# A change to a kernel

A Trainium2 kernel in raw Bass. Each change is traced through the code before it is run; then its result is given, and at the end why.

## The inputs

From the reference program:

~~~python
kernel_name = 'mk_recurrent_d2_jaxref_r8_5fe01c'
~~~

The reference program's inputs, by name, type and shape:

~~~text
L0_attn_x: float32 [32, 256, 128]
L0_attn_time_decay: float32 [128, 1]
L0_attn_time_first: float32 [128, 1]
L0_attn_time_mix: float32 [1, 1, 128]
L0_attn_Wk: float32 [128, 128]
L0_attn_Wv: float32 [128, 128]
L0_attn_Wr: float32 [128, 128]
L0_attn_Wo: float32 [128, 128]
L0_ffn_k0: bool [256, 512]
L0_ffn_k1: bool [512, 512]
L0_ffn_k2: bool [512, 128]
L0_ffn_s0: float32 []
L0_ffn_s1: float32 []
L0_ffn_s2: float32 []
L1_attn_W_in: float32 [128, 512]
L1_attn_conv_w: float32 [256, 1, 4]
L1_attn_conv_b: float32 [256]
L1_attn_W_x: float32 [256, 288]
L1_attn_W_dt: float32 [16, 256]
L1_attn_b_dt: float32 [256]
L1_attn_W_out: float32 [256, 128]
L1_ffn_shared_up: float32 [2, 64, 128]
L1_ffn_shared_down: float32 [2, 128, 64]
L1_ffn_routed_up: float32 [16, 64, 128]
L1_ffn_routed_down: float32 [16, 128, 64]
L1_ffn_router_w: float32 [16, 128]
~~~

## The kernel

This version passes the check below. Parts that the changes do not touch are left out, as marked.

~~~python
from contextlib import ExitStack
import math
import concourse.bass as bass
from concourse import mybir
ALU = mybir.AluOpType
ACT = mybir.ActivationFunctionType
AX = mybir.AxisListType
F32 = mybir.dt.float32
F16 = mybir.dt.float16
BF16 = mybir.dt.bfloat16
U8 = mybir.dt.uint8
P = 128
EPS = 1e-5
ARENA = 25 * 1024
WK_EPS = 1e-9
K_CAP = 60.0
SP_CAP = 30.0
XS = 2.0 ** 11
W0S = 2.0 ** -4
W1S = 2.0 ** -9
FS = 4.0 * 2.0 ** 2
ZS = 2.0 ** -21
SEM_NAMES = """
# ... lines 24 to 33 left out
def build(nc, A, out):
    B, T, C = A["L0_attn_x"].shape
    SEQ = 512 // T
    N = SEQ * T
    J = N // P
    G = B * T // N
    F = A["L0_ffn_k0"].shape[1]
    FC = F // P
    POOLED = 2
    DI = A["L1_attn_W_in"].shape[1] // 2
    IC = DI // P
    DS = A["L1_attn_W_dt"].shape[0]
    TAPS = A["L1_attn_conv_w"].shape[2]
    NR, E, _ = A["L1_ffn_routed_up"].shape
    NS = A["L1_ffn_shared_up"].shape[0]
    TOP_K = 4
    UC = (NS + NR) * E // P
    RC = NR * E // P
    assert G % 2 == 0
    GP = 3
    GV = RC - GP
    I_IN, I_UP, I_RW, I_WX, I_DT, I_CW, I_CB = range(7)
    NSC = 7
    XC_S, C_FAC, B_FAC, D_FAC = range(4)
    x_d = A["L0_attn_x"].rearrange("b t c -> (b t) c").rearrange("(g p j) c -> g p (j c)", p=P, j=J)
    out_d = out.rearrange("b t c -> (b t) c").rearrange("(g p j) c -> g p (j c)", p=P, j=J)
    with ExitStack() as ctx:
        def sb(name, shape, dt=F32):
            return ctx.enter_context(nc.sbuf_tensor(name, shape, dt))
        sem = {n: ctx.enter_context(nc.semaphore(n)) for n in SEM_NAMES}
        bank = [ctx.enter_context(nc.psum_tensor(f"bank{i}", [P, 512], F32)) for i in range(8)]
# ... lines 65 to 97 left out
        upH = sb("upH", [P, UC * P], F16)
        upL = sb("upL", [P, UC * P], F16)
        rwH = sb("rwH", [P, NR], F16)
        rwL = sb("rwL", [P, NR], F16)
        w_inH = sb("w_inH", [P, 2 * DI], F16)
        w_inL = sb("w_inL", [P, 2 * DI], F16)
        amax = sb("amax", [P, NSC])
        pow2 = sb("pow2", [P, NSC])
        wsc = sb("wsc", [P, NSC])
        inv = sb("inv", [P, NSC])
        xinv = sb("xinv", [P, 3])
        bnd = sb("bnd", [P, 2])
        fac = sb("fac", [P, 4])
        cws = sb("cws", [P, IC, TAPS])
        dnT = sb("dnT", [P, UC * P])
        wcH = sb("wcH", [P, IC, DI], F16)
        wcL = sb("wcL", [P, IC, DI], F16)
        wbs = sb("wbs", [P, IC])
        s1 = sb("s1", [P, IC, DS + 1])
        s1W = sb("s1W", [P, IC, P], F16)
        s2W = sb("s2W", [P, DI], F16)
        s2B = sb("s2B", [P, P], F16)
        st = sb("st", [P, J, 6])
        mv = sb("mv", [P, J, 2])
        ve = sb("ve", [P, J])
        rstd = sb("rstd", [P, J])
        xn = sb("xn", [P, J, P])
        xh = sb("xh", [P, N], F16)
        xl = sb("xl", [P, N], F16)
        thf = sb("thf", [P, N])
        gp = sb("gp", [P, N])
        sg = sb("sg", [P, N])
        prev = sb("prev", [P, SEQ, T])
        Pk = sb("Pk", [P, SEQ, T + 1])
        Pv = sb("Pv", [P, SEQ, T + 1])
        pe_ = sb("pe_", [P, J, NR + TOP_K])
        arena = sb("arena", [P, ARENA])
        used = {0: 0, 1: 0}
        def tile(layer, shape, dt=F32):
            size = math.prod(shape[1:]) * (2 if dt in (F16, BF16) else 4) // 4
            flat = arena[0:shape[0], used[layer]:used[layer] + size]
            used[layer] += size
            flat = flat if dt == F32 else flat.bitcast(dt)
            names = "abcd"[:len(shape) - 1]
            if len(names) == 1:
                return flat
            return flat.rearrange(f"p ({' '.join(names)}) -> p {' '.join(names)}", **dict(zip(names, shape[1:])))
        xm = tile(0, [P, N])
        ek = tile(0, [P, N])
# ... lines 147 to 182 left out
        H = tile(1, [P, IC, N])
# ... lines 184 to 211 left out
        WQ_ALL, WA_ALL, WK_ALL, WB_ALL = (16 * len(w) for w in (loads_q, loads_a, loads_k, loads_b))
# ... lines 213 to 218 left out
        UB, NB = len(up_b), len(up_b) + len(dn_b)
        assert len(up_b[-1]) == 2 and len(dn_b[-1]) == 1
        b_T, b_K, b_V, b_RX, b_Z0, b_Z1, b_S, b_F = bank
        q_T, q_Q, _, _, _, _, q_S, q_F = bank
        q_D = (bank[2], bank[3])
        q_U = (bank[4], bank[5])
        b_Z = ((b_K, b_V, b_Z0, b_Z1), (b_Z0, b_Z1, b_Z0, b_Z1))
        block = ctx.enter_context(nc.Block())
        def after(eng, semaphore, value):
            if not (isinstance(value, int) and value <= 0):
                eng.wait_ge(semaphore, value)
        def has(n):
            return not isinstance(n, int) or 0 <= n < G
        def at_most(n):
            return min(n, G) if isinstance(n, int) else n
        def bodies(eng, body, between={}):
            def peeled(n):
                body(n)
                if n in between:
                    between[n]()
            for n in range(3):
                peeled(n)
            with eng.Fori(3, G - 1) as n:
                body(n)
            for n in range(G - 1, G + 2):
                peeled(n)
        def paired(eng, body):
            for n in range(3):
                body(n, n % 2)
            with eng.Fori(0, (G - 4) // 2) as i:
                body(2 * i + 3, 1)
                body(2 * i + 4, 0)
            for n in range(G - 1, G + 2):
                body(n, n % 2)
        TAP_ORDER = ((0, 0), (0, 1), (1, 0), (0, 2), (1, 1), (1, 2))
        CONV_AT = {kt: i + 1 for i, kt in enumerate(TAP_ORDER)}
        CONV_DONE = [CONV_AT[k, TAPS - 2] for k in range(IC)]
        def xs_of(n):
            return x_all[:, bass.ds(n * N, N)]
        def seqs(ap):
            return ap.rearrange("p (s t) -> p s t", s=SEQ)
        @block.sync
        def _(sp):
            sp.dma_start(xs_of(0), x_d[0]).then_inc(sem["x_loaded"], 16)
            for dst, src in loads_q:
                sp.dma_start(dst, src).then_inc(sem["wq_loaded"], 16)
            sp.wait_ge(sem["x_loaded"], 16)
            sp.dma_start(xs_of(1), x_d[1]).then_inc(sem["x_loaded"], 16)
            sp.wait_ge(sem["rank_clear"], 2)
            for dst, src in loads_b:
                sp.dma_start(dst, src, allow_slow_non_contiguous=dst.shape[1] == IC).then_inc(sem["wb_loaded"], 16)
            with sp.Fori(2, G) as n:
                sp.wait_ge(sem["x_loaded"], n * 16)
                sp.dma_start(xs_of(n), x_d[bass.ds(n, 1)].rearrange("g p f -> (g p) f")).then_inc(sem["x_loaded"], 16)
            def store(n):
                sp.wait_ge(sem["b_out"], n + 1)
                dst = out_d[n] if isinstance(n, int) else out_d[bass.ds(n, 1)].rearrange("g p f -> (g p) f")
                sp.dma_start(dst, xs_of(n)).then_inc(sem["stored"], 16)
            for n in range(3):
                store(n)
            with sp.Fori(3, G) as n:
                store(n)
            sp.wait_ge(sem["stored"], 16 * G)
        @block.gpsimd
        def _(pool):
# ... lines 284 to 293 left out
            def normalise_step(n, ph, step):
# ... lines 295 to 299 left out
                elif step == 1:
                    after(pool, sem[ph + "xnT"], n)
                    g.tensor_tensor(xn[:, :, :], xs_of(n).rearrange("p (j c) -> p j c", j=J),
                                    mv[:, :, 0:1].to_broadcast([P, J, P]), ALU.subtract).then_inc(sem[ph + "centred"], 1)
                else:
                    pool.wait_ge(sem[ph + "rstd"], n + 1)
# ... lines 306 to 308 left out
            def normalise(n, ph):
                for step in range(3):
                    normalise_step(n, ph, step)
# ... lines 312 to 325 left out
            def layer0(n):
                f, m = n, n - 1
                if has(m):
                    for j in range(POOLED):
                        pool.wait_ge(sem["a_hi1"], FC * m + j + 1)
                        g.tensor_tensor(hl[:, 1, j, :], relu[:, j, :], hh[:, 1, j, :], ALU.subtract).then_inc(sem["a_low"], 1)
                    pool.wait_ge(sem["a_rec"], m + 1)
                    pool.wait_ge(sem["a_ysr"], m + 1)
# ... lines 334 to 347 left out
            def spread_of_rows(n):
                pool.wait_ge(sem["b_stat"], n + 1)
                g.tensor_tensor(ve[:, :], mv[:, :, 1], epsc[:, :], ALU.add).then_inc(sem["b_vareps"], 1)
                pool.wait_ge(sem["b_vareps"], n + 1)
                g.tensor_tensor(rstd[:, :], ve[:, :], neghalf[:, :], ALU.pow).then_inc(sem["b_rstd"], 1)
            def constants():
                pool.wait_ge(sem["absmax_ready"], NSC)
                g.partition_all_reduce(amax[:, :], amax[:, :], P, bass.bass_isa.ReduceOp.max).then_inc(sem["absmax_all"], 1)
            bodies(pool, layer0, {1: constants, G - 1: lambda: spread_of_rows(0)})
            def spread_gates(n):
                wide = [P, J, NR, P // NR]
                pool.wait_ge(sem["b_gt"], n + 1)
                pool.wait_ge(sem["b_rs"], n + 1)
                after(pool, sem["b_gtT"], n)
                g.tensor_tensor(gx[:, :, :, :], gt[:, :, :].unsqueeze(3).to_broadcast(wide),
                                rs[:, :].unsqueeze(2).unsqueeze(3).to_broadcast(wide), ALU.mult).then_inc(sem["b_gx"], 1)
            def layer1(n):
                f, m = n, n - 1
                if has(m):
                    for c in range(GV, RC):
                        pool.wait_ge(sem["b_act"], UC * m + c + 2)
                        after(pool, sem["b_down"], UC * m)
                        pool.wait_ge(sem["b_gate"], m + 1)
                        g.tensor_tensor(prod[:, c, :], act[:, c + 1, :], gate[:, :], ALU.mult).then_inc(sem["b_actp"], 1)
                if has(f) and has(f + 1):
                    spread_of_rows(f + 1)
                if has(f):
                    spread_gates(f)
                if has(m):
                    for k in range(IC):
                        pool.wait_ge(sem["b_cr"], IC * m + k + 1)
                        pool.wait_ge(sem["b_scan"], IC * m + k + 1)
                        after(pool, sem["b_s"], m)
                        g.tensor_tensor(yb[:, k, :], H[:, k, :], cr[:, k, :], ALU.mult).then_inc(sem["b_y"], 1)
            bodies(pool, layer1)
        @block.scalar
        def _(actv):
# ... lines 385 to 390 left out
            actv.wait_ge(sem["chan_ready"], 1)
            a.activation(tch[:, 1:2], tch[:, 0:1], ACT.Exp, scale=-1.0).then_inc(sem["chan_ready"], 1)
            a.activation(tch[:, 2:3], chan[:, 1:2], ACT.Exp).then_inc(sem["chan_ready"], 1)
            actv.wait_ge(sem["mix_ready"], 1)
            def high(layer, n, j):
                actv.wait_ge(sem[("a_z0", "a_z1")[layer]], FC * n + j + 1)
                if layer:
                    after(actv, sem["a_f"], n)
                src = b_Z[layer][j][:, :]
                if layer and j < POOLED:
                    after(actv, sem["a_low"], POOLED * n)
                    a.activation(relu[:, j, :], src, ACT.Relu).then_inc(sem["a_relu"], 1)
                    actv.wait_ge(sem["a_relu"], POOLED * n + j + 1)
                    src = relu[:, j, :]
                a.activation(hh[:, layer, j, :], src, ACT.Relu).then_inc(sem[("a_hi0", "a_hi1")[layer]], 1)
            def layer0(n):
                f, m = n, n - 1
                if has(f):
                    actv.wait_ge(sem["a_xnT"], f + 1)
                    after(actv, sem["a_xm"], f)
                    a.activation(prev[:, :, 1:T], seqs(b_T[:, :])[:, :, 0:T - 1], ACT.Copy,
                                 scale=tch[:, 3:4]).then_inc(sem["a_prev"], 1)
                    after(actv, sem["a_z0"], FC * f)
                    a.activation(xh[:, :], b_T[:, :], ACT.Copy, scale=XS).then_inc(sem["a_xh"], 1)
                if has(m):
                    high(1, m, 0)
# ... lines 417 to 423 left out
                if has(f):
                    actv.wait_ge(sem["a_ekm"], f + 1)
                    after(actv, sem["a_wk"], f)
                    a.activation(wkc[:, :], ekm[:, :], ACT.Copy, scale=tch[:, 2:3], bias=WK_EPS).then_inc(sem["a_wkc"], 1)
                if has(m):
                    high(1, m, 3)
                if has(f):
                    actv.wait_ge(sem["a_kv"], f + 1)
                    after(actv, sem["a_wkv"], f)
                    a.activation(kvc[:, :], kv[:, :], ACT.Copy, scale=tch[:, 2:3]).then_inc(sem["a_kvc"], 1)
                    actv.wait_ge(sem["a_r"], f + 1)
                    a.activation(thr[:, :], b_RX[:, :], ACT.Tanh, scale=0.5).then_inc(sem["a_thr"], 1)
                    high(0, f, 0)
                    actv.wait_ge(sem["a_thr"], f + 1)
                    after(actv, sem["a_ysr"], f)
                    a.activation(sr[:, :], thr[:, :], ACT.Copy, scale=0.5, bias=0.5).then_inc(sem["a_sr"], 1)
                    high(0, f, 1)
                    high(0, f, 2)
                    high(0, f, 3)
                if has(m):
                    actv.wait_ge(sem["a_f"], m + 1)
                    after(actv, sem["a_gp"], m)
                    if isinstance(m, int) and m == 0:
                        actv.wait_ge(sem["const_done"], 1)
                    a.activation(thf[:, :], b_F[:, :], ACT.Tanh, scale=c3[:, 2:3]).then_inc(sem["a_thf"], 1)
            def weights():
                turned_high(0)
                actv.wait_ge(sem["scales_ready"], 1)
                for i in range(UB):
                    actv.wait_ge(sem["prep_turned"], i + 1)
                    w = min(UC * P - 4 * i * P, 4 * P)
                    last = a.activation(upH[:, 4 * i * P:4 * i * P + w], (b_K, b_V)[i % 2][:, 0:w], ACT.Copy,
                                        scale=wsc[:, I_UP:I_UP + 1])
                    if i == UB - 1:
                        last = a.activation(rwH[:, :], (b_K, b_V)[i % 2][:, w:w + NR], ACT.Copy, scale=wsc[:, I_RW:I_RW + 1])
                    last.then_inc(sem["prep_high"], 1)
            def turned_high(n):
                actv.wait_ge(sem["b_xnT"], n + 1)
                after(actv, sem["b_up"], UC * n)
                a.activation(xh[:, :], q_T[:, :], ACT.Copy, scale=XS).then_inc(sem["b_xh"], 1)
            bodies(actv, layer0, {G: weights})
            GELU_SET, EXP_SET, SILU_SET = "gelu_and_others", "natural_log_exp_and_others", "silu_and_others"
            def layer1(n, par):
                f, m, t = n, n - 1, n - 2
                def gates_out():
                    actv.wait_ge(sem["b_gtT"], m + 1)
                    after(actv, sem["b_actg"], GV * m)
                    after(actv, sem["b_actp"], GP * m)
                    a.activation(gate[:, :], q_Q[:, :], ACT.Copy).then_inc(sem["b_gate"], 1)
                def ffn_silu():
                    actv.wait_ge(sem["b_down"], UC * (t + 1))
                    after(actv, sem["b_sg"], t)
                    a.activation(gp[:, :], q_F[:, :], ACT.Silu).then_inc(sem["b_g"], 1)
                def conv_input(k):
                    actv.wait_ge(sem["b_xin"], IC * f + k + 1)
                    after(actv, sem["b_conv"], IC * f * (TAPS - 1))
                    after(actv, sem["b_xc"], IC * f)
                    a.activation(u[:, k, :], q_U[k][:, :], ACT.Identity, scale=cws[:, k, TAPS - 1:TAPS],
                                 bias=cb[:, k:k + 1]).then_inc(sem["b_u0"], 1)
                def res_silu(k):
                    actv.wait_ge(sem["b_res"], IC * f + k + 1)
                    if has(t):
                        actv.wait_ge(sem["b_cr"], IC * t + k + 1)
                    a.activation(r[:, par, k, :], (q_T, q_S)[k][:, :], ACT.Silu,
                                 scale=xinv[:, I_IN:I_IN + 1]).then_inc(sem["b_r"], 1)
                def high_z():
                    actv.wait_ge(sem["b_z"], m + 1)
                    after(actv, sem["b_b"], m)
                    a.activation(z[:, :], q_D[0][:, :], ACT.Copy, scale=ZS).then_inc(sem["b_zh"], 1)
                def step_size(k):
                    actv.wait_ge(sem["b_d"], IC * m + k + 1)
                    after(actv, sem["b_delta"], IC * m)
                    a.activation(xdt[:, k, :], q_D[1 - k][:, :], ACT.Identity, scale=fac[:, D_FAC:D_FAC + 1],
                                 bias=bdt[:, k:k + 1]).then_inc(sem["b_xdt"], 1)
                def conv_silu(k):
                    actv.wait_ge(sem["b_conv"], IC * f * (TAPS - 1) + CONV_DONE[k])
                    if has(t):
                        actv.wait_ge(sem["b_bx"], IC * t + IC)
                    a.activation(xc[:, par, k, :], u[:, k, :], ACT.Silu).then_inc(sem["b_xc"], 1)
                def exponential(k):
                    actv.wait_ge(sem["b_xdt"], IC * m + k + 1)
                    a.activation(e_[:, k, :], xdt[:, k, :], ACT.Exp).then_inc(sem["b_e"], 1)
                def logarithm(k):
                    actv.wait_ge(sem["b_em"], IC * m + k + 1)
                    a.activation(e_[:, k, :], e_[:, k, :], ACT.Ln, bias=1.0).then_inc(sem["b_ln"], 1)
                def high_xc(k):
                    actv.wait_ge(sem["b_xc"], IC * f + k + 1)
                    after(actv, sem["b_c"], IC * f)
                    a.activation(xch[:, k, :], xc[:, par, k, :], ACT.Copy, scale=fac[:, XC_S:XC_S + 1]).then_inc(sem["b_xch"], 1)
                def gelu(c):
                    actv.wait_ge(sem["b_up"], UC * f + c + 1)
                    if has(m):
                        if c > GV:
                            actv.wait_ge(sem["b_actp"], GP * m + c - GV)
                        elif c:
                            actv.wait_ge(sem["b_actg"], GV * m + c)
                        else:
                            actv.wait_ge(sem["b_down"], UC * m + 1)
                    a.activation(act[:, c, :], q_U[c % 2][:, :], ACT.Gelu, scale=xinv[:, I_UP:I_UP + 1]).then_inc(sem["b_act"], 1)
                if has(m):
                    gates_out()
                if has(t):
                    ffn_silu()
                if has(f):
                    conv_input(0)
                    conv_input(1)
                if has(m):
                    high_z()
                    step_size(0)
                if has(f):
                    res_silu(0)
                if has(m):
                    step_size(1)
                if has(f):
                    res_silu(1)
                    conv_silu(0)
                    conv_silu(1)
                a.preload_act_table_set(EXP_SET)
                if has(m):
                    exponential(0)
                    exponential(1)
                if has(f):
                    actv.wait_ge(sem["b_lg"], f + 1)
                    after(actv, sem["b_gt"], f)
                    a.activation(pe_[:, :, 0:NR], lg[:, :, :], ACT.Exp, scale=xinv[:, I_RW:I_RW + 1]).then_inc(sem["b_pe"], 1)
                    high_xc(0)
                if has(m):
                    logarithm(0)
                    logarithm(1)
                a.preload_act_table_set(GELU_SET)
                if has(f):
                    gelu(0)
                    gelu(1)
                    high_xc(1)
                    for c in range(2, UC):
                        gelu(c)
                if has(f) and has(f + 1):
                    turned_high(f + 1)
                a.preload_act_table_set(SILU_SET)
            a.preload_act_table_set(SILU_SET)
            paired(actv, layer1)
        @block.vector
        def _(dve):
            v = nc.vector
            steps = [0]
            def link(ins):
                steps[0] += 1
                ins.then_inc(sem["chain"], 1)
                dve.wait_ge(sem["chain"], steps[0])
            def row_stats(n):
                for j in range(J):
                    last = v.bn_stats(st[:, j, :], x_all[:, bass.ds(n * N + j * P, P)])
                last.then_inc(sem["bn_done"], 1)
            def row_moments(ready):
                for j in range(J):
                    last = v.bn_aggr(mv[:, j, :], st[:, j, :])
                last.then_inc(ready, 1)
# ... lines 581 to 584 left out
            def links(*instructions):
                for ins in instructions:
                    steps[0] += 1
                    ins.then_inc(sem["chain"], 1)
                dve.wait_ge(sem["chain"], steps[0])
# ... lines 590 to 608 left out
            def low(layer, n, j):
                dve.wait_ge(sem[("a_hi0", "a_hi1")[layer]], FC * n + j + 1)
                v.scalar_tensor_tensor(hl[:, layer, j, :], b_Z[layer][j][:, :], 0.0, hh[:, layer, j, :],
                                       ALU.max, ALU.subtract).then_inc(sem[("a_lo0", "a_lo1")[layer]], 1)
            def layer0(n):
                f, m, t = n, n - 1, n - 2
                ahead = has(f) and has(f + 1)
                if has(f):
# ... lines 617 to 625 left out
                    after(dve, sem["a_z0"], FC * f)
                    v.scalar_tensor_tensor(xl[:, :], b_T[:, :], XS, xh[:, :], ALU.mult, ALU.subtract).then_inc(sem["a_xl"], 1)
                    if ahead:
                        row_moments(sem["a_stat"])
# ... lines 630 to 674 left out
            def magnitudes():
                flat = "p a b -> p (a b)"
                dve.wait_ge(sem["wb_loaded"], WB_ALL)
                dve.wait_ge(sem["const_ready"], 9)
                for i, w in ((I_IN, w_in[:, :]), (I_UP, up_n[:, :, :].rearrange(flat)), (I_RW, rw_n[:, :]),
                             (I_WX, wx[:, :, :].rearrange(flat)), (I_DT, wdt[:, :]),
                             (I_CW, cw[:, :, :].rearrange(flat)), (I_CB, cb[:, :])):
                    v.tensor_reduce(amax[0:w.shape[0], i:i + 1], w, AX.X, ALU.max,
                                    apply_absolute_value=True).then_inc(sem["absmax_ready"], 1)
            def col(t, i):
                return t[:, i:i + 1]
# ... lines 686 to 688 left out
                def pow2_of(dst, src):
                    return v.tensor_scalar(dst.bitcast(mybir.dt.int32), src.bitcast(mybir.dt.int32), 0x7F800000,
                                           None, ALU.bitwise_and)
# ... lines 692 to 708 left out
            def matrices():
# ... lines 710 to 716 left out
                def halves(high, low, src, factor):
                    link(v.tensor_scalar(high, src, factor, None, ALU.mult))
                    return v.scalar_tensor_tensor(low, src, factor, high, ALU.mult, ALU.subtract)
# ... lines 720 to 728 left out
                v.scalar_tensor_tensor(s1W[:, :, 96:96 + DS + 1], s1[:, :, :], col(wsc, I_WX), s1W[:, :, 96:96 + DS + 1],
                                       ALU.mult, ALU.subtract)
                v.scalar_tensor_tensor(s2W[64:96, :], wdt[64:96, :], wsc[64:96, I_DT:I_DT + 1], s2W[64:96, :],
                                       ALU.mult, ALU.subtract)
                for r in (0, 32, 96):
                    last = v.memset(s2B[r:r + 1, :], 1.0)
                last.then_inc(sem["prep_sbuf"], 1)
            def turned_matrices():
                flat = "p a b -> p (a b)"
                turned_low(0)
                for i in range(NB):
                    ps = (b_K, b_V)[i % 2]
                    b = i if i < UB else i - UB
                    w = min(UC * P - 4 * b * P, 4 * P)
                    part = slice(4 * b * P, 4 * b * P + w)
                    if i < UB:
                        dve.wait_ge(sem["prep_high"], i + 1)
                        last = v.scalar_tensor_tensor(upL[:, part], ps[:, 0:w], col(wsc, I_UP), upH[:, part],
                                                      ALU.mult, ALU.subtract)
                    else:
                        dve.wait_ge(sem["prep_turned"], i + 1)
                        last = v.tensor_copy(dnT[:, part], ps[:, 0:w])
                    if i == UB - 1:
                        last = v.scalar_tensor_tensor(rwL[:, :], ps[:, w:w + NR], col(wsc, I_RW), rwH[:, :],
                                                      ALU.mult, ALU.subtract)
                    last.then_inc(sem["prep_out"], 1)
            def turned_low(n):
                dve.wait_ge(sem["b_xh"], n + 1)
                after(dve, sem["b_up"], UC * n)
                v.scalar_tensor_tensor(xl[:, :], q_T[:, :], XS, xh[:, :], ALU.mult, ALU.subtract).then_inc(sem["b_xl"], 1)
            def normalised(n):
                dve.wait_ge(sem["b_rstd"], n + 1)
                after(dve, sem["b_xnT"], n)
                for j in range(J):
                    last = v.tensor_scalar(xn[:, j, :], x_all[:, bass.ds(n * N + j * P, P)], mv[:, j, 0:1],
                                           rstd[:, j:j + 1], ALU.subtract, ALU.mult)
                last.then_inc(sem["b_xn"], 1)
            bodies(dve, layer0, {0: magnitudes, 2: scales, G - 1: matrices, G: turned_matrices})
            def top_four(n):
                dve.wait_ge(sem["b_pe"], n + 1)
                v.reduce_sum(sm[:, :], pe_[:, :, 0:NR], AX.X).then_inc(sem["b_sum"], 1)
                for j in range(J):
# ... lines 771 to 780 left out
            def gates(n):
                dve.wait_ge(sem["b_rep"], n + 1)
                v.tensor_tensor(gt[:, :, :], pe_[:, :, 0:NR], rep[:, :, 0:NR], ALU.subtract).then_inc(sem["b_gt"], 1)
            def conv(n, k, t):
                if t == 0:
                    dve.wait_ge(sem["b_u0"], IC * n + k + 1)
                else:
                    dve.wait_ge(sem["b_conv"], IC * n * (TAPS - 1) + CONV_AT[k, t - 1])
                back = TAPS - 1 - t
                uk = seqs(u[:, k, :])[:, :, back:]
                v.scalar_tensor_tensor(uk, seqs(q_U[k][:, :])[:, :, 0:T - back], cws[:, k, t:t + 1], uk, ALU.mult, ALU.add)\
                    .then_inc(sem["b_conv"], 1)
            def layer1(n, par):
                f, m, t = n, n - 1, n - 2
                ahead = has(f) and has(f + 1)
                def gated(c):
                    dve.wait_ge(sem["b_act"], UC * m + c + 2)
                    after(dve, sem["b_down"], UC * m)
                    dve.wait_ge(sem["b_gate"], m + 1)
                    v.tensor_tensor(prod[:, c, :], act[:, c + 1, :], gate[:, :],
                                    ALU.mult).then_inc(sem["b_actg"], 1)
                def low_z():
                    dve.wait_ge(sem["b_zh"], m + 1)
                    v.scalar_tensor_tensor(z[32:64, :], q_D[0][32:64, :], ZS, z[32:64, :], ALU.mult,
                                           ALU.subtract).then_inc(sem["b_zl"], 1)
                def cap(k):
                    dve.wait_ge(sem["b_e"], IC * m + k + 1)
                    v.tensor_scalar(e_[:, k, :], e_[:, k, :], math.exp(SP_CAP), None, ALU.min).then_inc(sem["b_em"], 1)
                def softplus(k):
                    dve.wait_ge(sem["b_ln"], IC * m + k + 1)
                    v.tensor_tensor(delta[:, k, :], xdt[:, k, :], e_[:, k, :], ALU.max).then_inc(sem["b_delta"], 1)
                def output_weight(k):
                    dve.wait_ge(sem["b_c"], IC * m + k + 1)
                    dve.wait_ge(sem["b_r"], IC * m + k + 1)
                    after(dve, sem["b_y"], IC * m)
                    v.scalar_tensor_tensor(cr[:, k, :], q_D[1 - k][:, :], fac[:, C_FAC:C_FAC + 1], r[:, 1 - par, k, :],
                                           ALU.mult, ALU.mult).then_inc(sem["b_cr"], 1)
                def low_xc(k):
                    dve.wait_ge(sem["b_xch"], IC * f + k + 1)
                    v.scalar_tensor_tensor(xcl[:, k, :], xc[:, par, k, :], fac[:, XC_S:XC_S + 1], xch[:, k, :],
                                           ALU.mult, ALU.subtract).then_inc(sem["b_xcl"], 1)
                def scan_input(k):
                    v.scalar_tensor_tensor(bx[:, k, :], q_T[:, :], fac[:, B_FAC:B_FAC + 1], xc[:, 1 - par, k, :],
                                           ALU.mult, ALU.mult).then_inc(sem["b_bx"], 1)
                def state(k):
                    dve.wait_ge(sem["b_bx"], IC * m + k + 1)
                    dve.wait_ge(sem["b_delta"], IC * m + k + 1)
                    after(dve, sem["b_y"], IC * m)
                    for s in range(SEQ):
                        w = slice(s * T, (s + 1) * T)
                        last = v.tensor_tensor_scan(H[:, k, w], delta[:, k, w], bx[:, k, w], 0.0, ALU.mult, ALU.add)
                    last.then_inc(sem["b_scan"], 1)
                if ahead:
                    if isinstance(f, int) and f == G - 2:
                        dve.wait_ge(sem["a_x1"], G)
                    row_stats(f + 1)
                if has(t):
                    dve.wait_ge(sem["b_g"], t + 1)
                    dve.wait_ge(sem["b_s"], t + 1)
                    after(dve, sem["b_sgT"], t)
                    v.tensor_tensor(sg[:, :], q_S[:, :], gp[:, :], ALU.mult).then_inc(sem["b_sg"], 1)
                if has(f):
                    lp = q_Q[:, 0:J * NR].rearrange("p (j r) -> p j r", r=NR)
                    if ahead:
                        dve.wait_ge(sem["bn_done"], G + f + 2)
                    dve.wait_ge(sem["b_rout"], f + 1)
                    v.tensor_reduce(mx[:, :], lp, AX.X, ALU.max).then_inc(sem["b_mx"], 1)
                if ahead:
                    row_moments(sem["b_stat"])
                if has(f):
                    dve.wait_ge(sem["b_mx"], f + 1)
                    after(dve, sem["b_pe"], f)
                    v.tensor_tensor(lg[:, :, :], lp, mx[:, :].unsqueeze(2).to_broadcast([P, J, NR]),
                                    ALU.subtract).then_inc(sem["b_lg"], 1)
                if has(m):
                    gated(0)
                if has(f):
                    for k, tap in TAP_ORDER[:3]:
                        conv(f, k, tap)
                if has(m):
                    low_z()
                if has(f):
                    for k, tap in TAP_ORDER[3:]:
                        conv(f, k, tap)
                if ahead:
                    normalised(f + 1)
                if has(m):
                    gated(1)
                    gated(2)
                    output_weight(0)
                    gated(3)
                    cap(0)
                    cap(1)
# ... lines 874 to 881 left out
                    gated(4)
                    dve.wait_ge(sem["b_b"], m + 1)
                    scan_input(0)
                    scan_input(1)
                    softplus(0)
                    softplus(1)
                    state(0)
                    state(1)
                if has(f):
                    low_xc(0)
                    low_xc(1)
                if ahead:
                    turned_low(f + 1)
            paired(dve, layer1)
        @block.tensor
        def _(pe):
            def mm(ps, lhsT, rhs, start=True, stop=True):
                return nc.tensor.matmul(ps, lhsT, rhs, start=start, stop=stop)
            def split3(ps, wh, wl, h, l):
                mm(ps, wh, h, True, False)
                mm(ps, wh, l, False, False)
                return mm(ps, wl, h, False, True)
            def turn_rows(ps):
                for j in range(J):
                    last = nc.tensor.transpose(ps[:, j::J], xn[:, j, :], ident[:, :])
                return last
            def turn_back(ps):
                for j in range(J):
                    last = nc.tensor.transpose(ps[:, j * P:(j + 1) * P], sg[:, j::J], ident[:, :])
                return last
            pe.wait_ge(sem["wq_loaded"], WQ_ALL)
            pe.wait_ge(sem["ident_ready"], 1)
# ... lines 914 to 916 left out
            def layer0(n):
                f, m, t = n, n - 1, n - 2
                def hidden0(j):
                    if j < 2:
                        pe.wait_ge(sem[("a_ek", "a_kv")[j]], f + 1)
                    elif has(m):
                        pe.wait_ge(sem["a_lo1"], (FC - POOLED) * m + j - POOLED + 1)
                    mm(b_Z[0][j][:, :], w0[:, j * P:(j + 1) * P], xh[:, :], True, False)
                    mm(b_Z[0][j][:, :], w0[:, j * P:(j + 1) * P], xl[:, :], False, True).then_inc(sem["a_z0"], 1)
                def hidden1(j):
                    if j < 2:
                        pe.wait_ge(sem["a_lo0"], FC * m + FC)
                    else:
                        pe.wait_ge(sem["a_relu"], POOLED * m + j - 1)
                    for k in range(FC):
                        w = w1[:, k, j * P:(j + 1) * P]
                        mm(b_Z[1][j][:, :], w, hh[:, 0, k, :], k == 0, False)
                        last = mm(b_Z[1][j][:, :], w, hl[:, 0, k, :], False, k == FC - 1)
                    last.then_inc(sem["a_z1"], 1)
                if has(f):
                    pe.wait_ge(sem["a_xn"], f + 1)
                    after(pe, sem["a_xl"], f)
                    turn_rows(b_T).then_inc(sem["a_xnT"], 1)
                if has(m):
                    if isinstance(m, int) and m == 0:
# ... lines 942 to 949 left out
                if has(f):
# ... lines 951 to 953 left out
                    after(pe, sem["a_ek"], f)
                    mm(b_K[:, :], wsqT[:, 0, :], xm[:, :]).then_inc(sem["a_k"], 1)
                    after(pe, sem["a_kv"], f)
                    mm(b_V[:, :], wsqT[:, 1, :], xm[:, :]).then_inc(sem["a_v"], 1)
                if has(m):
                    hidden1(2)
                    hidden1(3)
                if has(f):
                    if has(t):
                        pe.wait_ge(sem["a_x1"], t + 1)
                    mm(b_RX[:, :], wsqT[:, 2, :], xm[:, :]).then_inc(sem["a_r"], 1)
                    pe.wait_ge(sem["a_xl"], f + 1)
                    if isinstance(f, int) and f == 0:
# ... lines 967 to 969 left out
                if has(m):
                    after(pe, sem["a_gp"], m)
                    for k in range(FC):
# ... lines 973 to 976 left out
                        mm(b_F[:, :], w2[:, k, :], hh[:, 1, k, :], k == 0, False)
                        last = mm(b_F[:, :], w2[:, k, :], hl[:, 1, k, :], False, k == FC - 1)
                    last.then_inc(sem["a_f"], 1)
                if has(m):
                    pe.wait_ge(sem["a_y"], m + 1)
                    after(pe, sem["a_sg"], m)
                    mm(b_S[:, :], wsqT[:, 3, :], ya[:, :]).then_inc(sem["a_s"], 1)
            def weights():
                pe.wait_ge(sem["b_xn"], 1)
                turn_rows(q_T).then_inc(sem["b_xnT"], 1)
                for i, batch in enumerate(batches):
                    if i >= 2:
                        pe.wait_ge(sem["prep_out"], i - 1)
                    col = 0
                    for src, width in batch:
                        rows, cols = src.shape[0], src.shape[1]
                        last = nc.tensor.transpose((b_K, b_V)[i % 2][0:cols, col:col + rows], src, ident[0:rows, 0:rows])
                        col += rows
                    last.then_inc(sem["prep_turned"], 1)
            bodies(pe, layer0, {G: weights})
            def xc_product(ps, wh, wl, i):
                w = slice(i * P, (i + 1) * P)
                for k in range(IC):
                    mm(ps[:, :], wh[:, k, w], xch[:, k, :], k == 0, False)
                    mm(ps[:, :], wh[:, k, w], xcl[:, k, :], False, False)
                    last = mm(ps[:, :], wl[:, k, w], xch[:, k, :], False, k == IC - 1)
                return last
            def layer1(n, par):
                f, m, t = n, n - 1, n - 2
                def product_in(ps, i):
                    w = slice(i * P, (i + 1) * P)
                    return split3(ps[:, :], w_inH[:, w], w_inL[:, w], xh[:, :], xl[:, :])
                def conv_in(i):
                    if has(m):
                        pe.wait_ge(sem["b_act"], UC * m + UC - 1 + i)
                    product_in(q_U[i], i).then_inc(sem["b_xin"], 1)
                def residual_in(i):
                    if i == 0:
                        after(pe, sem["b_bx"], IC * m)
                    elif has(t):
                        pe.wait_ge(sem["b_sg"], t + 1)
                    product_in((q_T, q_S)[i], IC + i).then_inc(sem["b_res"], 1)
                def low_rank():
                    after(pe, sem["b_cr"], IC * m)
                    for k in range(IC):
                        mm(q_D[0][:, :], s1W[:, k, :], xch[:, k, :], k == 0, False)
                        last = mm(q_D[0][:, :], s1W[:, k, :], xcl[:, k, :], False, k == IC - 1)
                    last.then_inc(sem["b_z"], 1)
                def steps(i):
                    pe.wait_ge(sem["b_zl"], m + 1)
                    mm(q_D[1 - i][:, :], s2W[:, i * P:(i + 1) * P], z[:, :]).then_inc(sem["b_d"], 1)
                def output_weights(i):
                    pe.wait_ge(sem["b_xdt"], IC * m + i + 1)
                    xc_product(q_D[1 - i], wcH, wcL, i).then_inc(sem["b_c"], 1)
                def expert_in(c):
                    if c >= 2:
                        pe.wait_ge(sem["b_act"], UC * f + c - 1)
                    else:
                        pe.wait_ge(sem["b_conv"], IC * f * (TAPS - 1) + CONV_DONE[c])
                    w = slice(c * P, (c + 1) * P)
                    split3(q_U[c % 2][:, :], upH[:, w], upL[:, w], xh[:, :], xl[:, :]).then_inc(sem["b_up"], 1)
                def expert_out(c):
                    if c > GV:
                        pe.wait_ge(sem["b_actp"], GP * m + c - GV)
                    elif c:
                        pe.wait_ge(sem["b_actg"], GV * m + c)
                    else:
                        pe.wait_ge(sem["b_act"], UC * m + 1)
                        after(pe, sem["b_g"], m)
                    h = prod[:, c - 1, :] if c else act[:, 0, :]
                    mm(q_F[:, :], dnT[:, c * P:(c + 1) * P], h, c == 0, c == UC - 1).then_inc(sem["b_down"], 1)
                def gates_turned():
                    pe.wait_ge(sem["b_gx"], f + 1)
                    pe.wait_ge(sem["b_lg"], f + 1)
                    if has(t):
                        pe.wait_ge(sem["b_out"], t + 1)
                    for j in range(J):
                        last = nc.tensor.transpose(q_Q[:, j::J], gx[:, j, :, :].rearrange("p r i -> p (r i)"), ident[:, :])
                    last.then_inc(sem["b_gtT"], 1)
                if has(f):
                    pe.wait_ge(sem["b_xl"], f + 1)
                    conv_in(0)
                    conv_in(1)
                    after(pe, sem["b_gate"], f)
                    for j in range(J):
                        ps = q_Q[:, j * NR:(j + 1) * NR]
                        mm(ps, xh[:, j::J], rwH[:, :], True, False)
                        mm(ps, xl[:, j::J], rwH[:, :], False, False)
                        last = mm(ps, xh[:, j::J], rwL[:, :], False, True)
                    last.then_inc(sem["b_rout"], 1)
                if has(m):
                    pe.wait_ge(sem["b_xcl"], IC * m + IC)
                    low_rank()
                if has(f):
                    residual_in(0)
                    residual_in(1)
                if has(t):
                    pe.wait_ge(sem["b_sg"], t + 1)
                    if has(f):
                        pe.wait_ge(sem["b_lg"], f + 1)
                    elif has(m):
                        pe.wait_ge(sem["b_gate"], m + 1)
                    else:
                        pe.wait_ge(sem["b_out"], t)
                    turn_back(q_Q).then_inc(sem["b_sgT"], 1)
                if has(m):
# ... lines 1083 to 1088 left out
                    if has(f):
                        pe.wait_ge(sem["b_r"], IC * f + 1)
                    else:
                        pe.wait_ge(sem["b_bx"], IC * m)
                    mm(q_T[:, :], s2B[:, :], z[:, :]).then_inc(sem["b_b"], 1)
                    expert_out(2)
                    expert_out(3)
                    expert_out(4)
                if has(f):
                    expert_in(0)
                    expert_in(1)
                for c in range(2, UC):
                    if has(f):
                        expert_in(c)
                    if has(m) and c >= 5:
                        expert_out(c)
                    if has(f) and c == 5:
                        gates_turned()
                    if has(f) and has(f + 1) and c == 6:
                        pe.wait_ge(sem["b_xn"], f + 2)
                        if has(m):
                            pe.wait_ge(sem["b_bx"], IC * m + IC)
                        else:
                            pe.wait_ge(sem["b_r"], IC * f + 1)
                        turn_rows(q_T).then_inc(sem["b_xnT"], 1)
                if has(m):
                    pe.wait_ge(sem["b_y"], IC * m + IC)
                    if has(f):
                        pe.wait_ge(sem["b_r"], IC * f + IC)
                    for k in range(IC):
                        last = mm(q_S[:, :], w_out[:, k, :], yb[:, k, :], k == 0, k == IC - 1)
                    last.then_inc(sem["b_s"], 1)
            pe.wait_ge(sem["a_x1"], G)
            pe.wait_ge(sem["prep_out"], NB)
            pe.wait_ge(sem["prep_sbuf"], 1)
            paired(pe, layer1)
_INS = ["L0_attn_x", "L0_attn_time_decay", "L0_attn_time_first", "L0_attn_time_mix", "L0_attn_Wk", "L0_attn_Wv",
# ... lines 1126 to 1129 left out
def kernel(**inputs):
# ... lines 1131 to 1133 left out
    from concourse.bass_utils import run_bass_kernel_spmd as _run
    nc = _bacc.Bacc("TRN2", target_bir_lowering=False, num_devices=1)
    arrays, args = {}, {}
    for name in _INS:
# ... lines 1138 to 1141 left out
        args[name] = nc.dram_tensor(f"in_{name}", a.shape, _mybir.dt.from_np(a.dtype), kind="ExternalInput").ap()
    out = nc.dram_tensor("out_0", inputs["L0_attn_x"].shape, F32, kind="ExternalOutput").ap()
# ... lines 1144 to 1147 left out
~~~

## The check

Each version is built for the chip and then run in the instruction-level simulator with its race detector on. The run must end, and the outputs must be finite and agree with the reference within bounds. A version can fail by a data race, a semaphore race, a deadlock, NaN or inf, wrong values, a read of memory that it has not written, or a refusal by the build. The simulator fills memory that was never written with NaN and refuses most reads of bytes that still belong to an earlier tile.

## Change 1, to the kernel above

~~~diff
--- before.py
+++ after.py
@@ -124,6 +124,8 @@
         xn = sb("xn", [P, J, P])
         xh = sb("xh", [P, N], F16)
         xl = sb("xl", [P, N], F16)
+        xh_ = sb("xh_", [P, N], F16)
+        xl_ = sb("xl_", [P, N], F16)
         thf = sb("thf", [P, N])
         gp = sb("gp", [P, N])
         sg = sb("sg", [P, N])
@@ -457,18 +459,18 @@
                     if i == UB - 1:
                         last = a.activation(rwH[:, :], (b_K, b_V)[i % 2][:, w:w + NR], ACT.Copy, scale=wsc[:, I_RW:I_RW + 1])
                     last.then_inc(sem["prep_high"], 1)
-            def turned_high(n):
+            def turned_high(n, par=0, ps=q_T):
                 actv.wait_ge(sem["b_xnT"], n + 1)
-                after(actv, sem["b_up"], UC * n)
-                a.activation(xh[:, :], q_T[:, :], ACT.Copy, scale=XS).then_inc(sem["b_xh"], 1)
+                after(actv, sem["b_up"], UC * (n - 1))
+                a.activation((xh, xh_)[par][:, :], ps[:, :], ACT.Copy, scale=XS).then_inc(sem["b_xh"], 1)
             bodies(actv, layer0, {G: weights})
             GELU_SET, EXP_SET, SILU_SET = "gelu_and_others", "natural_log_exp_and_others", "silu_and_others"
             def layer1(n, par):
                 f, m, t = n, n - 1, n - 2
                 def gates_out():
-                    actv.wait_ge(sem["b_gtT"], m + 1)
-                    after(actv, sem["b_actg"], GV * m)
-                    after(actv, sem["b_actp"], GP * m)
+                    actv.wait_ge(sem["b_gtT"], f + 1)
+                    after(actv, sem["b_actg"], GV * f)
+                    after(actv, sem["b_actp"], GP * f)
                     a.activation(gate[:, :], q_Q[:, :], ACT.Copy).then_inc(sem["b_gate"], 1)
                 def ffn_silu():
                     actv.wait_ge(sem["b_down"], UC * (t + 1))
@@ -520,15 +522,14 @@
                         else:
                             actv.wait_ge(sem["b_down"], UC * m + 1)
                     a.activation(act[:, c, :], q_U[c % 2][:, :], ACT.Gelu, scale=xinv[:, I_UP:I_UP + 1]).then_inc(sem["b_act"], 1)
-                if has(m):
-                    gates_out()
                 if has(t):
                     ffn_silu()
+                if has(m):
+                    high_z()
                 if has(f):
                     conv_input(0)
                     conv_input(1)
                 if has(m):
-                    high_z()
                     step_size(0)
                 if has(f):
                     res_silu(0)
@@ -557,8 +558,9 @@
                     high_xc(1)
                     for c in range(2, UC):
                         gelu(c)
-                if has(f) and has(f + 1):
-                    turned_high(f + 1)
+                        if c == 5 and has(f + 1):
+                            turned_high(f + 1, 1 - par, q_D[1])
+                    gates_out()
                 a.preload_act_table_set(SILU_SET)
             a.preload_act_table_set(SILU_SET)
             paired(actv, layer1)
@@ -752,10 +754,10 @@
                         last = v.scalar_tensor_tensor(rwL[:, :], ps[:, w:w + NR], col(wsc, I_RW), rwH[:, :],
                                                       ALU.mult, ALU.subtract)
                     last.then_inc(sem["prep_out"], 1)
-            def turned_low(n):
+            def turned_low(n, par=0, ps=q_T):
                 dve.wait_ge(sem["b_xh"], n + 1)
-                after(dve, sem["b_up"], UC * n)
-                v.scalar_tensor_tensor(xl[:, :], q_T[:, :], XS, xh[:, :], ALU.mult, ALU.subtract).then_inc(sem["b_xl"], 1)
+                after(dve, sem["b_up"], UC * (n - 1))
+                v.scalar_tensor_tensor((xl, xl_)[par][:, :], ps[:, :], XS, (xh, xh_)[par][:, :], ALU.mult, ALU.subtract).then_inc(sem["b_xl"], 1)
             def normalised(n):
                 dve.wait_ge(sem["b_rstd"], n + 1)
                 after(dve, sem["b_xnT"], n)
@@ -839,6 +841,8 @@
                     dve.wait_ge(sem["b_s"], t + 1)
                     after(dve, sem["b_sgT"], t)
                     v.tensor_tensor(sg[:, :], q_S[:, :], gp[:, :], ALU.mult).then_inc(sem["b_sg"], 1)
+                if has(m):
+                    low_z()
                 if has(f):
                     lp = q_Q[:, 0:J * NR].rearrange("p (j r) -> p j r", r=NR)
                     if ahead:
@@ -857,8 +861,6 @@
                 if has(f):
                     for k, tap in TAP_ORDER[:3]:
                         conv(f, k, tap)
-                if has(m):
-                    low_z()
                 if has(f):
                     for k, tap in TAP_ORDER[3:]:
                         conv(f, k, tap)
@@ -891,7 +893,7 @@
                     low_xc(0)
                     low_xc(1)
                 if ahead:
-                    turned_low(f + 1)
+                    turned_low(f + 1, 1 - par, q_D[1])
             paired(dve, layer1)
         @block.tensor
         def _(pe):
@@ -1003,9 +1005,10 @@
                 return last
             def layer1(n, par):
                 f, m, t = n, n - 1, n - 2
+                XH, XL = (xh, xh_)[par], (xl, xl_)[par]
                 def product_in(ps, i):
                     w = slice(i * P, (i + 1) * P)
-                    return split3(ps[:, :], w_inH[:, w], w_inL[:, w], xh[:, :], xl[:, :])
+                    return split3(ps[:, :], w_inH[:, w], w_inL[:, w], XH[:, :], XL[:, :])
                 def conv_in(i):
                     if has(m):
                         pe.wait_ge(sem["b_act"], UC * m + UC - 1 + i)
@@ -1034,7 +1037,7 @@
                     else:
                         pe.wait_ge(sem["b_conv"], IC * f * (TAPS - 1) + CONV_DONE[c])
                     w = slice(c * P, (c + 1) * P)
-                    split3(q_U[c % 2][:, :], upH[:, w], upL[:, w], xh[:, :], xl[:, :]).then_inc(sem["b_up"], 1)
+                    split3(q_U[c % 2][:, :], upH[:, w], upL[:, w], XH[:, :], XL[:, :]).then_inc(sem["b_up"], 1)
                 def expert_out(c):
                     if c > GV:
                         pe.wait_ge(sem["b_actp"], GP * m + c - GV)
@@ -1053,6 +1056,9 @@
                     for j in range(J):
                         last = nc.tensor.transpose(q_Q[:, j::J], gx[:, j, :, :].rearrange("p r i -> p (r i)"), ident[:, :])
                     last.then_inc(sem["b_gtT"], 1)
+                if has(m):
+                    pe.wait_ge(sem["b_xcl"], IC * m + IC)
+                    low_rank()
                 if has(f):
                     pe.wait_ge(sem["b_xl"], f + 1)
                     conv_in(0)
@@ -1060,13 +1066,10 @@
                     after(pe, sem["b_gate"], f)
                     for j in range(J):
                         ps = q_Q[:, j * NR:(j + 1) * NR]
-                        mm(ps, xh[:, j::J], rwH[:, :], True, False)
-                        mm(ps, xl[:, j::J], rwH[:, :], False, False)
-                        last = mm(ps, xh[:, j::J], rwL[:, :], False, True)
+                        mm(ps, XH[:, j::J], rwH[:, :], True, False)
+                        mm(ps, XL[:, j::J], rwH[:, :], False, False)
+                        last = mm(ps, XH[:, j::J], rwL[:, :], False, True)
                     last.then_inc(sem["b_rout"], 1)
-                if has(m):
-                    pe.wait_ge(sem["b_xcl"], IC * m + IC)
-                    low_rank()
                 if has(f):
                     residual_in(0)
                     residual_in(1)
@@ -1104,13 +1107,10 @@
                         expert_out(c)
                     if has(f) and c == 5:
                         gates_turned()
-                    if has(f) and has(f + 1) and c == 6:
+                    if has(f) and has(f + 1) and c == 4:
                         pe.wait_ge(sem["b_xn"], f + 2)
-                        if has(m):
-                            pe.wait_ge(sem["b_bx"], IC * m + IC)
-                        else:
-                            pe.wait_ge(sem["b_r"], IC * f + 1)
-                        turn_rows(q_T).then_inc(sem["b_xnT"], 1)
+                        after(pe, sem["b_cr"], IC * (m + 1))
+                        turn_rows(q_D[1]).then_inc(sem["b_xnT"], 1)
                 if has(m):
                     pe.wait_ge(sem["b_y"], IC * m + IC)
                     if has(f):
~~~

### Trace

1. The diff in order.
- SBUF: adds `xh_` and `xl_`, each [128, 512] F16, 1 KiB per partition.
- ACT `turned_high(n, par, ps)`: selectable buffer and bank; the `b_up` wait drops from UC*n to UC*(n-1).
- ACT `gates_out`: index m becomes f, and the call moves to the end of `if has(f)`.
- ACT order: `high_z` goes before `conv_input`; `turned_high(f + 1, 1 - par, q_D[1])` follows gelu(5).
- DVE: `turned_low` gets the same arguments and the looser wait; `low_z` moves up behind the `sg` product.
- PE: `XH, XL` are chosen by par; `low_rank` moves to the front; `turn_rows` targets q_D[1] (bank 3) at c == 4 with a `b_cr` wait, and the old `b_bx`/`b_r` waits go.

2. Are the double-buffer parities consistent? `weights` fills block 0 with the defaults, so xh and xl, and layer1(0, 0) reads par 0. At n=0 `turned_high(1, 1)` writes xh_, and layer1(1, 1) reads xh_. At n=1 block 2 goes to xh, read at n=2 with par 0. The loop runs 2i+3 with par 1 and 2i+4 with par 0, up to n=G-2. G is even, so n=G-1 has par 1, and G-2 (par 0) filled xh_. All three consumers (product_in, router, expert_in) use XH/XL, and `turned_low` subtracts from the same par of xh. No unwritten buffer is read.

3. Does the looser `b_up` wait protect the overwritten buffer? Iteration f writes block f+1 into the buffer of block f-1. The wait is UC*((f+1)-1) = UC*f, which is every `expert_in` of blocks 0 to f-1. At f=1, block 2 overwrites xh (block 0) after b_up >= UC. The router and `residual_in` reads of block 0 are earlier on PE, where matmuls complete in program order as the Trainium skill states on its TensorE page. The DVE read of xh in `turned_low` precedes `b_xl`, on which PE waited before those experts. At n=0 the value is 0 and xh_ has no readers. For block 0 the value is -UC, which `after` skips, just as the old zero was skipped. The write is covered.

4. Is bank 3 free for `turn_rows` at c == 4? Its users are `steps(0)` and `output_weights(0)` on PE, `step_size(0)` on ACT and `output_weight(0)` on DVE. The new wait is b_cr >= IC*(m+1), both cr results of block m. `output_weight(0)` itself waits for b_c, whose producer waited b_xdt, so the ACT read is over as well. At n=0 the value is 0; bank 3 was b_RX in layer 0, and the PE prologue waits a_x1 >= G before layer 1. The layer0 DVE reads of b_RX are partly left out; the prologue's a_x1 wait is the printed guard. At n=1 the wait is IC.

5. Can bank 3 be overwritten before both readers finish? ACT reads after b_xnT >= f+2, DVE after b_xh >= f+2, so the two never overlap. The next writer is `steps(0)` in iteration n+1. PE there executes `pe.wait_ge(sem["b_xl"], f + 1)` before it, which is turned_low of that very block. At n=G no f exists, but the last turn was for block G-1, during G-2, and its b_xl was waited at G-1. `low_rank`, which now precedes that b_xl wait, writes only bank 2. The two banks stay separate.

6. What did the removed waits protect? They guarded q_T (bank 0). `residual_in(0)` still waits b_bx >= IC*m, all bx of block t. At n=1 that is 0: is the n=0 residual already read by res_silu(0)? PE at n=1 first waits b_xcl >= IC; low_xc(0) waited b_xch, and high_xc(0) sits behind res_silu(0) on ACT, a strict FIFO queue. Later PE also waits b_xl >= 2, behind gelu(5). The B product on q_T keeps its b_r or b_bx wait. For block 0, turned_low read q_T before b_xl >= 1. This hazard has a line closing it.

7. Does moving `low_rank` forward break bank 2? It waits b_xcl IC*m+IC and b_cr IC*m. The last readers of bank 2 for block t are step_size(1) and output_weight(1), both behind b_cr. `high_z` waits b_z >= m+1 and b_b >= m, so z is no longer read by the former steps and B products. `low_z` waits b_zh, and `steps` waits b_zl. Partition slices and dtypes are unchanged.

8. `gates_out` shift. At n=0: b_gtT >= 1, other values 0. It writes gate(0), so b_gate=1. At n=1 gated(0) and pool wait b_gate >= 1; then gates_out waits b_gtT >= 2, b_actg >= GV, b_actp >= GP, so every read of gate(0) is done. The last call is n=G-1, giving b_gate=G; n=G needs m+1=G. The total is unchanged. On q_Q, the router in n+1 waits b_gate >= n+1, after the copy; turn_back at n=G waits b_gate >= G, after the copy too. Gate never loses a value early.

9. Could the new order form a cycle? Trace a middle n. PE low_rank needs only low_xc from n-1. ACT ffn_silu(t) needs b_down UC*(t+1) from PE in n-1, and high_z needs b_z. DVE sg(t) needs ffn_silu and b_s from n-1, then low_z needs high_z. DVE then needs b_rout; PE router needs b_gate >= n, from ACT's end of n-1, whose own needs are b_gtT of n-1 (PE, c=5) and products of block n-2. None of those depends on iteration n.

10. Further into the same iteration: PE at c=4 holds on b_xn f+2 and b_cr. DVE normalised(f+1) needs pool rstd, which follows products of m with b_gate already m+1. output_weight(0) and the caps need ACT exponentials, which precede gelu. The call of output_weight(1) lies in left-out DVE lines 874 to 881; PE's calls of steps and output_weights lie in left-out 1083 to 1088. On printed lines, both sit before the waits in question: DVE after cap(1) and before gated(4), PE before the B product.

11. ACT gelu(5) needs expert_in(5), which PE issues after the turn, and gated(4) when GV is 5. Neither needs turned_high(f+1). turned_high then needs only b_xnT, already posted. PE expert_in(8) needs gelu(6), which waits behind turned_high; its b_up condition is already met. DVE's turned_low comes last and needs b_xh, posted mid-gelu. At the end gates_out needs PE gates_turned at c=5, whose b_out t+1 wait depends on turn_back earlier on PE. At n=0 the absent blocks only drop waits; at n=G turn_back and the B product wait b_gate and b_bx instead, both raised in the iteration before. No cycle appears.

12. Are operands legal? The transpose output is F32 in PSUM bank 3, one 2 KiB bank with J strided columns, the same shape as before. ACT and DVE write F16 to SBUF, and DVE takes a single PSUM input. Each wait uses a semaphore with a single incrementing engine. Growth is 2 KiB per partition against an unknown total, since several allocations are not printed.

13. Weighing: no fault is found. The riskiest new access is the transposition into q_D[1] while block m still uses it; `after(pe, sem["b_cr"], IC * (m + 1))` closes it, with the next iteration's `b_xl` wait on the far side. The remaining doubt is in the left-out lines and the SBUF total. The forecast is a pass.

Verdict before the run: it passes the check (chance of passing: 85 in 100).

### Result

The version failed with a data race.

~~~text
PsumBankConflict: PSUM bank conflict (core 0): Activation READ(bank4) and the earlier PE WRITE(bank4) both use PSUM bank 4, partitions 0-31, and nothing orders them: the earlier instruction is PE instruction #1053 and engine Activation is only synchronized with PE instructions through #1046.
Prior Instruction I-3180 :  PE Matmult out=[dt.float32@bank4_set:[[512, 128], [1, 512]]] in=[dt.float16@xh__set:[[512, 128], [1, 512]], dt.float16@w_inL_set:[[512, 128], [1, 128]]] start_tensor_calc=False stop_tensor_calc=True tile_size=(128, 128) tile_position=(0, 0)  update:S[b_xin]++1
Current Instruction I-796 : ACT Activation wait:S[b_up]>=9 out=[dt.float32@arena_set+11516:[[25600, 128], [1, 512]]] in=[dt.float32@bank4_set:[[512, 128], [1, 512]], 0, dt.float32@xinv_set+1:[[3, 128], [1, 1]], 0] func=ActivationFunctionType.Gelu  update:S[b_act]++1
~~~

## Trying a fix

The message sets ACT's gelu read of bank 4, waiting `b_up` >= 9, against PE's #1053, a `conv_in(0)` product on `xh_`, so n = 1; ACT is ordered behind PE only through #1046. RC = GV + 3, and the numbers fit UC = 9: the read is then gelu(8) of block 0. `conv_in(0)` waits 9*0 + 9 - 1 + 0 = 8, met by gelu(7), although chunk 8 also uses q_U[0]. Previously `b_xl` followed `turned_high` behind every gelu. Calling `turned_high(f + 1, 1 - par, q_D[1])` at c == 5 removed that cover. The repair must put the first product behind the last gelu that reads its bank, which with these banks means all UC activations. Waiting in `conv_in` does this and keeps the early turn; `conv_in(1)` already waits for that total. The router's `b_gate` wait covers later PE work.

~~~diff
--- before.py
+++ after.py
@@ -1012,5 +1012,5 @@
                 def conv_in(i):
                     if has(m):
-                        pe.wait_ge(sem["b_act"], UC * m + UC - 1 + i)
+                        pe.wait_ge(sem["b_act"], UC * (m + 1))
                     product_in(q_U[i], i).then_inc(sem["b_xin"], 1)
                 def residual_in(i):
~~~

Waiting for UC * (m + 1) puts both input products behind the last gelu of block m, whichever bank it reads. That gelu needs only the preceding iteration's expert products, activations and turn, so no cycle arises. No count or allocation changes. Bank 3 and bank 0 have printed waits on both sides. The remaining risk is a second fault in the left-out lines that the first report hid. Chance of passing: 88 in 100.

The patched version passed the check.

The pass confirms that waiting for all UC activations orders `conv_in(0)` behind the last gelu; the patched version was not run on a chip. The patch cures the fault, since that gelu reads the very bank being written. The only overlap it removes, that of the first input product with the last gelu, was the race itself. The early turn and the double buffers stay.

## Why change 1 failed

The rule is in the code: `conv_in(i)` may overwrite `q_U[i]` only after the last `gelu` that reads that bank. With an odd UC, that is the last gelu of the block for `q_U[0]`. Before the change, `turned_high` behind every gelu in ACT's strict FIFO supplied this order.

A chip would be exposed too: the gelu can read overwritten data, and the Trainium skill's PSUM page says that TensorE and ScalarE overlapping on one bank and quadrant raise `PSUM_COLLISION`.

The trace in hindsight. No step checked `q_U` after the reordering. Step 6 came closest: "Later PE also waits b_xl >= 2, behind gelu(5)". It used that fact for `q_T` only and did not ask which reads the old position behind `gelu(8)` had protected. Step 11 followed `turned_high` among the gelus for cycles alone, and step 7 looked at the early part of the PE body only for bank 2. Step 13 then took the turn into `q_D[1]` for the riskiest access. Step 10 is also wrong, without bearing on the failure, where it says that `output_weight(0)` needs the exponentials: it waits for `b_c`, whose producer waits for `b_xdt`, and for `b_r` and the earlier `b_y`; only the caps wait for `b_e`.

The printed code sufficed. `gated(4)` with GP = 3 gives GV = 5 and RC = 8, and `prod[:, c - 1, :]` beside `act[:, 0, :]` gives UC = 9. Step 11 already named `expert_in(8)`, so the numbers were at hand. Step 2's parity of `xh_` and `xl_` holds, and the patched version ended without a deadlock.

To carry over. When a semaphore's producer moves earlier in an engine's FIFO, list every read and write that its old place behind other instructions covered. Recount each remaining direct wait with the real trip count, matching the parity of alternating banks to the exact instruction that count reaches.
